# A change to a kernel

A Trainium2 kernel in raw Bass for eight cores. Each change is traced through the code before it is run; then its result is given, and at the end why.

## The inputs

From the reference program:

~~~python
kernel_name = 'mk_seq_preln_d1_jaxref_1024_676e24'
def setup_inputs(seed: int = 0):
    np.random.seed(seed)
    _w = jnp.asarray
    def _L0_attn_setup():
        import jax, jax.numpy as jnp
        import numpy as np
        key = jax.random.key(seed)
        k1, k2, k3 = jax.random.split(key, 3)
        B, S, D, N = (2, 2048, 1024, 16)
        H = D // N
        x = jax.random.normal(k1, (B, S, D), dtype=jnp.float32)
        W_qkv = jax.random.normal(k2, (N, D, 3 * H), dtype=jnp.float32) / np.sqrt(D).astype(np.float32)
        W_out = jax.random.normal(k3, (N, H, D), dtype=jnp.float32) / np.sqrt(D).astype(np.float32)
        return {'x': x, 'W_qkv': W_qkv, 'W_out': W_out}
    _L0_attn_in = _L0_attn_setup()
    def _L0_ffn_setup():
        import jax, jax.numpy as jnp
        import numpy as np
        B, S, D = (4, 2048, 1024)
        N_EXPERTS, EXPERT_SIZE = (16, 256)
        WIDTH = N_EXPERTS * EXPERT_SIZE
        key = jax.random.key(seed)
        k_x, k_w1, k_w2, k_g = jax.random.split(key, 4)
        x = jax.random.normal(k_x, (B, S, D), dtype=jnp.float32)
        w1 = jax.random.normal(k_w1, (D, WIDTH), dtype=jnp.float32) / np.sqrt(D).astype(np.float32)
        b1 = jnp.zeros((WIDTH,), dtype=jnp.float32)
        w2 = jax.random.normal(k_w2, (WIDTH, D), dtype=jnp.float32) / np.sqrt(WIDTH).astype(np.float32)
        b2 = jnp.zeros((D,), dtype=jnp.float32)
        return {'x': x, 'w1': w1, 'b1': b1, 'w2': w2, 'b2': b2}
    _L0_ffn_in = _L0_ffn_setup()
    _d = {
        "L0_attn_x": _L0_attn_in["x"],
        "L0_attn_W_qkv": _L0_attn_in["W_qkv"],
        "L0_attn_W_out": _L0_attn_in["W_out"],
        "L0_ffn_w1": _L0_ffn_in["w1"],
        "L0_ffn_b1": _L0_ffn_in["b1"],
        "L0_ffn_w2": _L0_ffn_in["w2"],
        "L0_ffn_b2": _L0_ffn_in["b2"],
    }
    _x0 = _d["L0_attn_x"]
    _d["L0_attn_x"] = jax.random.normal(jax.random.fold_in(jax.random.key(seed), 1), (8, 2048, 1024), dtype=_x0.dtype)
    del _x0
    return _d
~~~

## The kernel

This version passes the check below.

~~~python
import numpy as np
from contextlib import ExitStack
import concourse.bass as bass
import concourse.mybir as mybir
from concourse.bass_utils import run_bass_kernel_spmd
F32 = mybir.dt.float32
BF16 = mybir.dt.bfloat16
AF = mybir.ActivationFunctionType
ALU = mybir.AluOpType
AP = bass.AP
S = 2048
D = 1024
NH = 16
HD = 64
NPAIR = NH // 2
TC = 16
DC = 8
W1N = 4096
NWW = 32
TF = 512
NG = S // TF
EPS = 1e-5
MASKBIG = 3e38
STEPS = [(qb, j) for qb in range(4) for j in range(4 * qb + 4)]
NST = len(STEPS)
NSTEP = NPAIR * NST
FILL = (
    [8, 0, 0, 0]
    + [6, 1, 1, 0, 0, 1, 1, 1]
    + [5, 1, 1, 1, 1, 1, 1, 1, 1, 0, 0, 1]
    + [7, 2, 2, 2, 2, 0, 0, 2, 2, 2, 2, 2, 2, 2, 2, 0]
)
NP = 4
def step_cols(n):
    pair, si = divmod(n, NST)
    qb, j = STEPS[si]
    qlo = max(128 * j, 512 * qb)
    return pair, qb, j, qlo, 512 * (qb + 1) - qlo, qlo - 512 * qb
def is_last(n):
    qb, j = STEPS[n % NST]
    return j == 4 * qb + 3
def is_diag(n):
    qb, j = STEPS[n % NST]
    return j >= 4 * qb
def diags(n):
    return 16 * (n // NST) + sum(is_diag(i) for i in range(n % NST))
def build_program():
    nc = bass.Bass("TRN2", target_bir_lowering=False)
    x_d = nc.dram_tensor("x", [S, D], F32, kind="ExternalInput")
    wqk_d = nc.dram_tensor("wqk", [NPAIR, 128, DC * 256], F32, kind="ExternalInput")
    wv_d = nc.dram_tensor("wv", [128, DC * D], F32, kind="ExternalInput")
    wout_d = nc.dram_tensor("wout", [NH, HD, D], F32, kind="ExternalInput")
    w1_d = nc.dram_tensor("w1", [D, W1N], F32, kind="ExternalInput")
    b1_d = nc.dram_tensor("b1", [128, NWW], F32, kind="ExternalInput")
    w2_d = nc.dram_tensor("w2", [W1N, D], F32, kind="ExternalInput")
    b2_d = nc.dram_tensor("b2", [1, D], F32, kind="ExternalInput")
    identf_d = nc.dram_tensor("identf", [128, 128], F32, kind="ExternalInput")
    maskd_d = nc.dram_tensor("maskd", [128, 128], F32, kind="ExternalInput")
    y_d = nc.dram_tensor("y", [S, D], F32, kind="ExternalOutput")
    w1b_d = nc.dram_tensor("w1b", [8, 128, DC * 512], BF16, kind="Internal")
    w2b_d = nc.dram_tensor("w2b", [128, NWW * D], BF16, kind="Internal")
    with ExitStack() as ctx:
        def sb(name, shape, dt):
            return ctx.enter_context(nc.sbuf_tensor(name, shape, dt))
        def sem(name):
            return ctx.enter_context(nc.semaphore(name))
        x_sb = sb("x_sb", [128, TC, D], F32)
        lnf_sb = sb("lnf_sb", [128, DC, S], BF16)
        wstage = sb("wstage", [128, 8, 1024], BF16)
        identb = sb("identb_sb", [128, 128], BF16)
        maskd = sb("maskd_sb", [128, 128], BF16)
        b1c_sb = sb("b1c_sb", [128, NWW], F32)
        ones_sb = sb("ones_sb", [128, 128], BF16)
        WB_sb = sb("WB_sb", [128, D], F32)
        WBp_sb = sb("WBp_sb", [128, NPAIR, HD], F32)
        with nc.sbuf_tensor("lntm_sb", [128, 4, D], BF16) as lntm_sb:
            pass
        osc_sb = sb("osc_sb", [128, 2, 1024], F32)
        bst_sb = sb("bst_sb", [128, 2, 12], F32)
        bag_sb = sb("bag_sb", [128, 16, 2], F32)
        rsd_sb = sb("rsd_sb", [128, 16, 2], F32)
        cst_sb = sb("cst_sb", [128, 1], F32)
        actx = ExitStack()
        def asb(name, shape, dt):
            return actx.enter_context(nc.sbuf_tensor(name, shape, dt))
        v_all = asb("v_all", [128, TC, NPAIR, 192], BF16)
        qpair = asb("qpair", [128, 2, S], BF16)
        kpair = asb("kpair", [128, 2, S], BF16)
        p_sb = asb("p_sb", [128, NP, 1024], BF16)
        rec_sb = asb("rec_sb", [128, 2, 512], F32)
        t_sb = asb("t_sb", [128, TC, 128], BF16)
        actx.close()
        w2hi_sb = sb("w2hi_sb", [128, 16, D], BF16)
        h1_sb = sb("h1_sb", [128, NWW, TF], BF16)
        lnf2_sb = sb("lnf2_sb", [128, 2, DC, TF], BF16)
        arena = ctx.enter_context(nc.psum_tensor([128, 8, 512], F32))
        AR = 8 * 512
        def bankap(b, n=512, row0=0, rows=128):
            return AP(arena, row0 * AR + b * 512, [[AR, rows], [1, n]])
        def w2ap(ww, col):
            if ww < 16:
                return AP(lnf_sb, ww * D + col, [[16 * D, 128], [1, 512]])
            return AP(w2hi_sb, (ww - 16) * D + col, [[16 * D, 128], [1, 512]])
        def slotap(s, dims):
            return AP(wstage, s * 1024, [[8 * 1024, 128]] + dims)
        x_in = [sem(f"x_in{i}") for i in range(4)]
        cst_in, mask_in, b1_in = sem("cst_in"), sem("mask_in"), sem("b1_in")
        wout_in = [sem(f"wout_in{i}") for i in range(4)]
        wv_in = [sem(f"wv_in{i}") for i in range(8)]
        wqk_in = [sem(f"wqk_in{i}") for i in range(4)]
        w1_cast, w2_cast = sem("w1_cast"), sem("w2_cast")
        w1b_in = [sem(f"w1b_in{i}") for i in range(2)]
        w2b_in = [sem(f"w2b_in{i}") for i in range(4)]
        b2_in, y_out = sem("b2_in"), sem("y_out")
        pe_wb, pe_tp, pe_v, pe_qk = sem("pe_wb"), sem("pe_tp"), sem("pe_v"), sem("pe_qk")
        pe_s, pe_pv = sem("pe_s"), sem("pe_pv")
        pe_qkh, pe_pvh = sem("pe_qkh"), sem("pe_pvh")
        pe_f1, pe_f2 = sem("pe_f1"), sem("pe_f2")
        act_sd, act_lnf, act_v = sem("act_sd"), sem("act_lnf"), sem("act_v")
        act_p, act_rec = sem("act_p"), sem("act_rec")
        dve_init, dve_wb, dve_st = sem("dve_init"), sem("dve_wb"), sem("dve_st")
        dve_rstd, dve_ln, dve_qk = sem("dve_rstd"), sem("dve_ln"), sem("dve_qk")
        dve_oc, dve_t, dve_mask = sem("dve_oc"), sem("dve_t"), sem("dve_mask")
        dve_h1, dve_y = sem("dve_h1"), sem("dve_y")
        pool_b2, pool_ones = sem("pool_b2"), sem("pool_ones")
        def sync(e):
            for q in range(4):
                if q > 0:
                    e.wait_ge(x_in[q - 1], 16)
                e.dma_start(
                    AP(x_sb, q * 4 * D, [[TC * D, 128], [D, 4], [1, D]]),
                    AP(x_d, q * 4 * 128 * D, [[D, 128], [128 * D, 4], [1, D]]),
                ).then_inc(x_in[q], 16)
            e.dma_start(b1c_sb[:, :], b1_d.ap()).then_inc(b1_in, 16)
            def w1_load(n):
                e.dma_start(
                    slotap(4 * (n % 2), [[1, DC * 512]]),
                    AP(w1b_d, (n % 8) * 128 * DC * 512, [[DC * 512, 128], [1, DC * 512]]),
                ).then_inc(w1b_in[n % 2], 16)
            e.wait_ge(w1_cast, 16 * 8)
            for n in range(2):
                e.wait_ge(pe_qk, 24 + 8 * n)
                w1_load(n)
            e.wait_ge(w2_cast, 16 * 8)
            for i in range(4):
                if i == 2:
                    e.wait_ge(pe_pv, NSTEP)
                buf = lnf_sb if i < 2 else w2hi_sb
                e.dma_start(
                    AP(buf, (i % 2) * 8 * D, [[16 * D, 128], [1, 8 * D]]),
                    AP(w2b_d, i * 8 * D, [[NWW * D, 128], [1, 8 * D]]),
                ).then_inc(w2b_in[i], 16)
            for g in range(NG):
                for n in range(8 * g + 2, min(8 * g + 10, 8 * NG)):
                    e.wait_ge(pe_f1, 4 * (n - 2) + 4)
                    w1_load(n)
                for i in range(8 * g, 8 * g + 8):
                    e.wait_ge(dve_y, i + 1)
                    e.dma_start(
                        AP(y_d, (i // 2) * 128 * D + 512 * (i % 2), [[D, 128], [1, 512]]),
                        x_sb[:, i // 2, 512 * (i % 2):512 * (i % 2) + 512],
                    ).then_inc(y_out, 16)
            e.wait_ge(b1_in, 16)
            for i in range(4):
                e.wait_ge(x_in[i], 16)
                e.wait_ge(w2b_in[i], 16)
            for i in range(2):
                e.wait_ge(w1b_in[i], 16 * 16)
            e.wait_ge(y_out, 16 * 8 * NG)
        def gpsimd(e):
            e.dma_start(identb[:, :], identf_d.ap()).then_inc(cst_in, 16)
            e.dma_start(maskd[:, :], maskd_d.ap()).then_inc(mask_in, 16)
            for k in range(4):
                if k == 0:
                    e.wait_ge(x_in[0], 16)
                e.dma_start(
                    slotap(2 * k, [[1024, 2], [1, 1024]]),
                    AP(wout_d, k * 256 * D, [[D, 128], [128 * D, 2], [1, D]]),
                ).then_inc(wout_in[k], 16)
            for dc in range(DC):
                e.wait_ge(pe_wb, dc // 2 + 1)
                e.dma_start(
                    slotap(dc, [[1, D]]), AP(wv_d, dc * D, [[DC * D, 128], [1, D]])
                ).then_inc(wv_in[dc], 16)
            e.memset(
                AP(v_all, 64, [[TC * NPAIR * 192, 128], [192, TC * NPAIR], [1, 64]]), 1.0
            ).then_inc(pool_ones)
            e.wait_ge(dve_wb, 1)
            e.dma_start(WB_sb[:, :], AP(b2_d, 0, [[0, 128], [1, D]])).then_inc(b2_in, 16)
            for n in range(NPAIR):
                if n == 0:
                    e.wait_ge(pe_v, TC)
                if n >= 4:
                    e.wait_ge(pe_qk, 4 * (n - 4) + 4)
                e.dma_start(
                    slotap(2 * (n % 4), [[1, DC * 256]]),
                    AP(wqk_d, n * 128 * DC * 256, [[DC * 256, 128], [1, DC * 256]]),
                ).then_inc(wqk_in[n % 4], 16)
                if n >= 4:
                    for k in range(2 * n - 8, 2 * n - 6):
                        e.dma_start(
                            AP(w1b_d, k * 128 * DC * 512, [[DC * 512, 128], [512, DC], [1, 512]]),
                            AP(w1_d, 512 * k, [[W1N, 128], [128 * W1N, DC], [1, 512]]),
                        ).then_inc(w1_cast, 16)
                        e.dma_start(
                            AP(w2b_d, 4 * k * D, [[NWW * D, 128], [D, 4], [1, D]]),
                            AP(w2_d, 4 * k * 128 * D, [[D, 128], [128 * D, 4], [1, D]]),
                        ).then_inc(w2_cast, 16)
            e.wait_ge(b2_in, 16)
            for c in range(TC):
                e.wait_ge(dve_ln, TC + c + 1)
                e.tensor_add(x_sb[:, c, :], x_sb[:, c, :], WB_sb[:, :]).then_inc(pool_b2)
            e.wait_ge(cst_in, 16)
            e.wait_ge(mask_in, 16)
            e.wait_ge(w1_cast, 16 * 8)
            e.wait_ge(w2_cast, 16 * 8)
            for i in range(4):
                e.wait_ge(wout_in[i], 16)
            for i in range(8):
                e.wait_ge(wv_in[i], 16)
            for i in range(4):
                e.wait_ge(wqk_in[i], 32)
        def tensor(e):
            def transposes(buf, bank):
                for dc in range(DC):
                    mm = e.matmul(
                        AP(arena, bank * 512 + dc * 128, [[AR, 128], [1, 128]]),
                        lntm_sb[:, buf, dc * 128:(dc + 1) * 128], identb[:, :],
                        start=True, stop=True, skip_group_check=True)
                mm.then_inc(pe_tp)
            def v_chunk(c):
                e.wait_ge(act_lnf, c + 1)
                if c == 1:
                    e.wait_ge(dve_wb, 1)
                if c >= 2:
                    e.wait_ge(act_v, c - 1)
                for h in range(2):
                    for dc in range(DC):
                        if c == 0 and h == 0:
                            e.wait_ge(wv_in[dc], 16)
                        mm = e.matmul(
                            bankap(4 + 2 * (c % 2) + h),
                            lnf_sb[:, dc, c * 128:(c + 1) * 128],
                            wstage[:, dc, h * 512:(h + 1) * 512],
                            start=(dc == 0), stop=(dc == DC - 1),
                            skip_group_check=True)
                mm.then_inc(pe_v)
            def qk(pair, m):
                g, turn, dc = m // 16, m // 8 % 2, m % 8
                if m == 0:
                    e.wait_ge(wqk_in[pair % 4], 16 * (pair // 4 + 1))
                if dc == 0 and turn == 0 and pair + g > 0:
                    e.wait_ge(dve_qk, 8 * pair + 2 * g)
                if dc == 0 and turn == 1:
                    e.wait_ge(pe_qkh, 4 * pair + g + 1)
                for isk in range(2):
                    r = 64 * (isk ^ turn)
                    mm = e.matmul(
                        bankap(6 + isk),
                        AP(wstage, r * 8192 + (pair % 4) * 2048 + dc * 256 + isk * 128,
                           [[8 * 1024, 64], [1, 128]]),
                        lnf_sb[r:r + 64, dc, g * 512:(g + 1) * 512],
                        start=(dc == 0 and turn == 0), stop=(dc == DC - 1 and turn == 1),
                        skip_group_check=True)
                if dc == DC - 1:
                    mm.then_inc(pe_qk if turn else pe_qkh)
            def score(n):
                pair, qb, j, qlo, w, off = step_cols(n)
                pr, bank = pair % 2, 2 * (n % 2)
                if j == 0:
                    e.wait_ge(dve_qk, 8 * pair + 2 * qb + 2)
                for h in range(2):
                    mm = e.matmul(
                        AP(arena, (bank + h) * 512 + off, [[AR, 128], [1, w]]),
                        kpair[h * 64:(h + 1) * 64, pr, j * 128:(j + 1) * 128],
                        qpair[h * 64:(h + 1) * 64, pr, qlo:qlo + w],
                        start=True, stop=True, skip_group_check=True)
                mm.then_inc(pe_s)
            def pv(n, k):
                pair, qb, j, _, w, off = step_cols(n)
                turn = k ^ (n & 1)
                if k == 0:
                    e.wait_ge(act_p, n + 1)
                    if is_diag(n):
                        e.wait_ge(dve_mask, diags(n + 1))
                else:
                    e.wait_ge(pe_pvh, n + 1)
                for h in range(2):
                    r = 64 * (h ^ turn)
                    mm = e.matmul(
                        AP(arena, (4 + h) * 512 + off, [[AR, 128], [1, w]]),
                        v_all[r:r + 64, j, pair, 64 * h:64 * h + 128],
                        AP(p_sb, r * NP * 1024 + (n % NP) * 1024 + h * 512,
                           [[NP * 1024, 64], [1, w]]),
                        start=(j == 0 and k == 0), stop=(j == 4 * qb + 3 and k == 1),
                        skip_group_check=True)
                mm.then_inc(pe_pv if k else pe_pvh)
            e.wait_ge(dve_init, 1)
            for kc in range(DC):
                if kc % 2 == 0:
                    e.wait_ge(wout_in[kc // 2], 16)
                for h in range(2):
                    mm = e.matmul(
                        bankap(6 + h), ones_sb[:, 0:128],
                        wstage[:, kc, h * 512:(h + 1) * 512],
                        start=(kc == 0), stop=(kc == DC - 1), skip_group_check=True)
                if kc % 2 == 1:
                    mm.then_inc(pe_wb)
            e.wait_ge(cst_in, 16)
            for c in range(TC):
                e.wait_ge(dve_ln, c + 1)
                if c >= 2:
                    e.wait_ge(act_lnf, c - 1)
                transposes(c % 4, 2 * (c % 2))
                if c >= 2:
                    v_chunk(c - 2)
            v_chunk(TC - 2)
            v_chunk(TC - 1)
            e.wait_ge(act_lnf, TC)
            e.wait_ge(act_v, TC)
            for m in range(64):
                qk(0, m)
            score(0)
            score(1)
            e.wait_ge(act_p, 1)
            score(2)
            e.wait_ge(pool_ones, 1)
            for n in range(NSTEP):
                pair, qb, j, _, _, _ = step_cols(n)
                m = sum(FILL[:n % NST])
                fill = list(range(m, m + FILL[n % NST])) if pair + 1 < NPAIR else []
                if j > 0:
                    pv(n, 0)
                if n + 3 < NSTEP:
                    e.wait_ge(act_p, n + 2)
                    score(n + 3)
                if j == 0:
                    for m in fill[:-1]:
                        qk(pair + 1, m)
                    fill = fill[-1:]
                    if n > 0:
                        e.wait_ge(dve_oc, 2 * (4 * pair + qb))
                    pv(n, 0)
                for m in fill:
                    qk(pair + 1, m)
                pv(n, 1)
            e.wait_ge(dve_oc, 8 * NPAIR)
            for t in range(4):
                e.wait_ge(dve_ln, TC + t + 1)
                if t >= 2:
                    e.wait_ge(act_lnf, TC + t - 1)
                transposes(t, 4 + 2 * (t % 2))
            for g in range(NG):
                e.wait_ge(act_lnf, TC + 4 * g + 4)
                for ww in range(NWW):
                    n = NWW * g + ww
                    if ww % 4 == 0:
                        e.wait_ge(w1b_in[(n // 4) % 2], 16 * (n // 8 + 1))
                    if n >= 4:
                        e.wait_ge(dve_h1, n - 3)
                    for dc in range(DC):
                        mm = e.matmul(
                            bankap(ww % 4, TF),
                            AP(wstage, 4 * ((n // 4) % 2) * 1024 + dc * 512 + (ww % 4) * 128,
                               [[8 * 1024, 128], [1, 128]]),
                            lnf2_sb[:, g % 2, dc, :],
                            start=(dc == 0), stop=(dc == DC - 1), skip_group_check=True)
                    mm.then_inc(pe_f1)
                    if g + 1 < NG and ww in (16, 18, 20, 22):
                        t = (ww - 16) // 2
                        e.wait_ge(dve_ln, TC + 4 * (g + 1) + t + 1)
                        if t > 0:
                            e.wait_ge(act_lnf, TC + 4 * (g + 1) + t)
                        transposes(t, 4)
                for i in range(8 * g, 8 * g + 8):
                    c2, dh = (i // 2) % 4, i % 2
                    if i >= 2:
                        e.wait_ge(dve_y, i - 1)
                    for ww in range(NWW):
                        if i == 0 and ww % 8 == 0:
                            e.wait_ge(w2b_in[ww // 8], 16)
                        if i == 8 * g and ww >= 28:
                            e.wait_ge(dve_h1, NWW * g + ww + 1)
                        mm = e.matmul(
                            bankap(6 + dh), h1_sb[:, ww, 128 * c2:128 * c2 + 128],
                            w2ap(ww, 512 * dh),
                            start=(ww == 0), stop=(ww == NWW - 1), skip_group_check=True)
                    mm.then_inc(pe_f2)
        def scalar(e):
            def std(k, i0):
                e.wait_ge(dve_st, 4 * k + 4)
                e.activation(
                    AP(rsd_sb, i0 * 2, [[32, 128], [2, 4]]),
                    AP(bag_sb, i0 * 2 + 1, [[32, 128], [2, 4]]),
                    AF.Sqrt, bias=cst_sb[:, 0:1]).then_inc(act_sd)
            def lnf_evict(idx, dst, bank):
                e.wait_ge(pe_tp, idx + 1)
                e.activation(
                    dst, AP(arena, bank * 512, [[AR, 128], [128, 8], [1, 128]]),
                    AF.Identity).then_inc(act_lnf)
            def v_evict(c):
                e.wait_ge(pe_v, c + 1)
                e.activation(
                    AP(v_all, c * NPAIR * 192,
                       [[TC * NPAIR * 192, 128], [192, NPAIR], [128, 2], [1, HD]]),
                    AP(arena, (4 + 2 * (c % 2)) * 512,
                       [[AR, 128], [128, NPAIR], [64, 2], [1, HD]]),
                    AF.Identity).then_inc(act_v)
            e.wait_ge(dve_init, 2)
            std(0, 0)
            for c in range(TC):
                if c % 4 == 0 and c < 12:
                    std(c // 4 + 1, c + 4)
                lnf_evict(c, lnf_sb[:, :, c * 128:c * 128 + 128], 2 * (c % 2))
                if c >= 2:
                    v_evict(c - 2)
            v_evict(TC - 2)
            v_evict(TC - 1)
            def reciprocal(ep):
                e.wait_ge(dve_oc, 2 * ep + 2)
                if ep >= 2:
                    e.wait_ge(dve_t, ep - 1)
                rec = rec_sb[:, ep % 2, :]
                e.activation(rec_sb[0:64, ep % 2, :], osc_sb[64:128, ep % 2, 0:512], AF.Ln)
                e.activation(rec_sb[64:128, ep % 2, :], osc_sb[0:64, ep % 2, 512:1024], AF.Ln)
                e.drain()
                e.activation(rec, rec, AF.Exp, scale=-1.0).then_inc(act_rec)
            ep = 0
            for n in range(NSTEP):
                _, _, _, _, w, off = step_cols(n)
                e.wait_ge(pe_s, n + 1)
                if n >= NP:
                    e.wait_ge(pe_pv, n - NP + 1)
                e.activation(
                    AP(p_sb, (n % NP) * 1024, [[NP * 1024, 128], [512, 2], [1, w]]),
                    AP(arena, 2 * (n % 2) * 512 + off, [[AR, 128], [512, 2], [1, w]]),
                    AF.Exp, scale=0.125).then_inc(act_p)
                if n >= 4 and is_last(n - 4):
                    reciprocal(ep)
                    ep += 1
            reciprocal(ep)
            for g in range(NG):
                std(4 + g, 4 * (g % 2))
                for t in range(4):
                    lnf_evict(
                        TC + 4 * g + t, lnf2_sb[:, g % 2, :, t * 128:t * 128 + 128],
                        4 + 2 * (t % 2) if g == 0 else 4)
        def vector(e):
            def stats(src, idx):
                pb = idx % 2
                e.drain()
                e.bn_stats(bst_sb[:, pb, 0:6], x_sb[:, src, 0:512])
                e.bn_stats(bst_sb[:, pb, 6:12], x_sb[:, src, 512:1024])
                e.drain()
                e.bn_aggr(bag_sb[:, idx, :], bst_sb[:, pb, :]).then_inc(dve_st)
            def rstd(k, i0):
                e.drain()
                e.wait_ge(act_sd, k + 1)
                e.reciprocal(
                    AP(rsd_sb, i0 * 2 + 1, [[32, 128], [2, 4]]),
                    AP(rsd_sb, i0 * 2, [[32, 128], [2, 4]])).then_inc(dve_rstd)
            def normalize(k, src, idx, buf, used):
                if used > 0:
                    e.wait_ge(pe_tp, used)
                e.drain()
                e.wait_ge(dve_rstd, k + 1)
                e.tensor_scalar(
                    lntm_sb[:, buf, :], x_sb[:, src, :],
                    bag_sb[:, idx, 0:1], rsd_sb[:, idx, 1:2],
                    op0=ALU.subtract, op1=ALU.mult).then_inc(dve_ln)
            def qk_evict(pair, g):
                e.wait_ge(pe_qk, 4 * pair + g + 1)
                for isk, dst in enumerate((qpair, kpair)):
                    e.tensor_copy(
                        dst[:, pair % 2, g * 512:(g + 1) * 512], bankap(6 + isk)
                    ).then_inc(dve_qk)
            def mask(n):
                e.wait_ge(act_p, n + 1)
                p = AP(p_sb, (n % NP) * 1024, [[NP * 1024, 128], [512, 2], [1, 128]])
                e.tensor_tensor(
                    p, p, AP(maskd, 0, [[128, 128], [0, 2], [1, 128]]), op=ALU.min
                ).then_inc(dve_mask)
            def o_copy(n):
                pair, qb, _, _, _, _ = step_cols(n)
                ep = 4 * pair + qb
                e.wait_ge(pe_pv, n + 1)
                for h in range(2):
                    e.tensor_copy(
                        osc_sb[:, ep % 2, h * 512:(h + 1) * 512], bankap(4 + h)
                    ).then_inc(dve_oc)
            def o_finish(ep, part):
                pair, qb = divmod(ep, 4)
                rb = 512 * (ep % 2)
                if part == 0:
                    e.wait_ge(act_rec, ep + 1)
                    e.tensor_mul(
                        AP(rec_sb, rb, [[1024, 128], [32, 16], [1, 32]]),
                        AP(rec_sb, rb, [[1024, 128], [32, 16], [1, 32]]),
                        AP(WBp_sb, pair * HD + 16 * qb, [[NPAIR * HD, 128], [1, 16], [0, 32]]))
                elif part < 5:
                    h, par = divmod(part - 1, 2)
                    if part == 1:
                        e.drain()
                    e.tensor_mul(
                        AP(t_sb, par * 64 * TC * 128 + h * 64 + 16 * qb,
                           [[TC * 128, 64], [128, TC], [1, 16]]),
                        AP(osc_sb, h * 64 * 2048 + (ep % 2) * 1024 + h * 512 + par,
                           [[2048, 64], [2, TC], [32, 16]]),
                        AP(rec_sb, h * 64 * 1024 + rb + par, [[1024, 64], [2, TC], [32, 16]]))
                else:
                    e.drain()
                    xs = AP(x_sb, 128 * pair + 16 * qb,
                            [[TC * D, 128], [D, TC], [64, 2], [1, 16]])
                    e.tensor_add(
                        xs, xs,
                        AP(t_sb, 16 * qb, [[TC * 128, 128], [128, TC], [64, 2], [1, 16]]),
                    ).then_inc(dve_t)
            e.memset(ones_sb[:, :], 1.0).then_inc(dve_init)
            e.memset(cst_sb[:, 0:1], EPS).then_inc(dve_init)
            e.wait_ge(pe_wb, 4)
            e.tensor_copy(
                WBp_sb[0:64, :, :], AP(arena, 6 * 512, [[AR, 64], [128, NPAIR], [1, HD]]))
            e.tensor_copy(
                WBp_sb[64:128, :, :],
                AP(arena, 64 * AR + 6 * 512 + 64, [[AR, 64], [128, NPAIR], [1, HD]])
            ).then_inc(dve_wb)
            for q in range(5):
                if q < 4:
                    e.wait_ge(x_in[q], 16)
                    for c in range(4 * q, 4 * q + 4):
                        stats(c, c)
                    rstd(q, 4 * q)
                if q > 0:
                    for c in range(4 * q - 4, 4 * q):
                        normalize(q - 1, c, c, c % 4, c - 3)
            for g in range(4):
                qk_evict(0, g)
            e.wait_ge(mask_in, 16)
            for n in range(NSTEP + 10):
                if n < NSTEP:
                    pair, si = divmod(n, NST)
                    if is_diag(n):
                        mask(n)
                    if pair + 1 < NPAIR:
                        for g in range(sum(FILL[:si]) // 16, sum(FILL[:si + 1]) // 16):
                            qk_evict(pair + 1, g)
                for part in range(5, -1, -1):
                    last = n - 5 - part
                    if 0 <= last < NSTEP and is_last(last):
                        o_finish(4 * (last // NST) + STEPS[last % NST][0], part)
                if n < NSTEP and is_last(n):
                    o_copy(n)
            for t in range(4):
                stats(t, t)
            rstd(4, 0)
            for t in range(4):
                normalize(4, t, t, t, TC)
            e.wait_ge(b1_in, 16)
            for g in range(NG):
                i0 = 4 * ((g + 1) % 2)
                for ww in range(NWW):
                    e.wait_ge(pe_f1, NWW * g + ww + 1)
                    e.tensor_scalar(
                        h1_sb[:, ww, :], bankap(ww % 4, TF), b1c_sb[:, ww:ww + 1], 0.0,
                        op0=ALU.add, op1=ALU.max).then_inc(dve_h1)
                    if g + 1 < NG:
                        if ww in (1, 3, 5, 7):
                            t = ww // 2
                            stats(4 * (g + 1) + t, i0 + t)
                        if ww == 9:
                            rstd(5 + g, i0)
                        if ww in (11, 12, 13, 14):
                            t = ww - 11
                            normalize(5 + g, 4 * (g + 1) + t, i0 + t, t, TC + 4 * g + 4)
                for i in range(8 * g, 8 * g + 8):
                    c, dh = i // 2, i % 2
                    e.wait_ge(pe_f2, i + 1)
                    if dh == 0:
                        e.wait_ge(pool_b2, c + 1)
                    e.tensor_add(
                        x_sb[:, c, 512 * dh:512 * dh + 512], bankap(6 + dh),
                        x_sb[:, c, 512 * dh:512 * dh + 512]).then_inc(dve_y)
        with nc.Block() as block:
            block.sync(sync)
            block.gpsimd(gpsimd)
            block.tensor(tensor)
            block.vector(vector)
            block.scalar(scalar)
    return nc
def kernel(L0_attn_x, L0_attn_W_qkv, L0_attn_W_out, L0_ffn_w1, L0_ffn_b1,
           L0_ffn_w2, L0_ffn_b2):
    x = np.ascontiguousarray(np.asarray(L0_attn_x, dtype=np.float32))
    wqkv = np.ascontiguousarray(np.asarray(L0_attn_W_qkv, dtype=np.float32))
    wqk = np.ascontiguousarray(
        wqkv[:, :, :128].reshape(NPAIR, 2, DC, 128, 2, HD).transpose(0, 3, 2, 4, 1, 5)
    ).reshape(NPAIR, 128, DC * 256)
    wv = np.ascontiguousarray(
        wqkv[:, :, 128:].reshape(NH, DC, 128, HD).transpose(2, 1, 0, 3)
    ).reshape(128, DC * D)
    wout = np.ascontiguousarray(np.asarray(L0_attn_W_out, dtype=np.float32))
    w1 = np.ascontiguousarray(np.asarray(L0_ffn_w1, dtype=np.float32))
    b1 = np.ascontiguousarray(np.asarray(L0_ffn_b1, dtype=np.float32).reshape(NWW, 128).T)
    w2 = np.ascontiguousarray(np.asarray(L0_ffn_w2, dtype=np.float32))
    b2 = np.ascontiguousarray(np.asarray(L0_ffn_b2, dtype=np.float32)).reshape(1, -1)
    identf = np.eye(128, dtype=np.float32)
    maskd = np.triu(np.full((128, 128), MASKBIG, dtype=np.float32))
    nc = build_program()
    in_maps = []
    for b in range(8):
        in_maps.append({
            "x": np.ascontiguousarray(x[b]),
            "wqk": wqk, "wv": wv, "wout": wout, "w1": w1, "b1": b1,
            "w2": w2, "b2": b2, "identf": identf, "maskd": maskd,
        })
    res = run_bass_kernel_spmd(nc, in_maps, core_ids=list(range(8)))
    out = np.stack([np.asarray(r["y"]) for r in res.results], axis=0)
    return out
~~~

## The check

Each version is built for the chip and then run in the instruction-level simulator with its race detector on. The run must end, and the outputs must be finite and agree with the reference within bounds. A version can fail by a data race, a semaphore race, a deadlock, NaN or inf, wrong values, a read of memory that it has not written, or a refusal by the build. The simulator fills memory that was never written with NaN and refuses most reads of bytes that still belong to an earlier tile.

## Change 1, to the kernel above

~~~diff
--- before.py
+++ after.py
@@ -24,6 +24,7 @@
 STEPS = [(qb, j) for qb in range(4) for j in range(4 * qb + 4)]
 NST = len(STEPS)
 NSTEP = NPAIR * NST
+NEP = 4 * NPAIR
 FILL = (
     [8, 0, 0, 0]
     + [6, 1, 1, 0, 0, 1, 1, 1]
@@ -56,9 +57,11 @@
     b2_d = nc.dram_tensor("b2", [1, D], F32, kind="ExternalInput")
     identf_d = nc.dram_tensor("identf", [128, 128], F32, kind="ExternalInput")
     maskd_d = nc.dram_tensor("maskd", [128, 128], F32, kind="ExternalInput")
+    selm_d = nc.dram_tensor("selm", [128, 16], F32, kind="ExternalInput")
     y_d = nc.dram_tensor("y", [S, D], F32, kind="ExternalOutput")
     w1b_d = nc.dram_tensor("w1b", [8, 128, DC * 512], BF16, kind="Internal")
     w2b_d = nc.dram_tensor("w2b", [128, NWW * D], BF16, kind="Internal")
+    recd_d = nc.dram_tensor("recd", [2, 1024], F32, kind="Internal")
     with ExitStack() as ctx:
         def sb(name, shape, dt):
             return ctx.enter_context(nc.sbuf_tensor(name, shape, dt))
@@ -80,6 +83,10 @@
         bag_sb = sb("bag_sb", [128, 16, 2], F32)
         rsd_sb = sb("rsd_sb", [128, 16, 2], F32)
         cst_sb = sb("cst_sb", [128, 1], F32)
+        rc_sb = sb("rc_sb", [128, 2, 8], F32)
+        rcw_sb = sb("rcw_sb", [128, 2, 8], F32)
+        WBc_sb = sb("WBc_sb", [128, NEP], F32)
+        selm_sb = sb("selm_sb", [128, 16], F32)
         actx = ExitStack()
         def asb(name, shape, dt):
             return actx.enter_context(nc.sbuf_tensor(name, shape, dt))
@@ -105,6 +112,8 @@
             return AP(wstage, s * 1024, [[8 * 1024, 128]] + dims)
         x_in = [sem(f"x_in{i}") for i in range(4)]
         cst_in, mask_in, b1_in = sem("cst_in"), sem("mask_in"), sem("b1_in")
+        selm_in, rc_in, rcd_out = sem("selm_in"), sem("rc_in"), sem("rcd_out")
+        rec_in = [sem(f"rec_in{i}") for i in range(2)]
         wout_in = [sem(f"wout_in{i}") for i in range(4)]
         wv_in = [sem(f"wv_in{i}") for i in range(8)]
         wqk_in = [sem(f"wqk_in{i}") for i in range(4)]
@@ -121,6 +130,7 @@
         dve_init, dve_wb, dve_st = sem("dve_init"), sem("dve_wb"), sem("dve_st")
         dve_rstd, dve_ln, dve_qk = sem("dve_rstd"), sem("dve_ln"), sem("dve_qk")
         dve_oc, dve_t, dve_mask = sem("dve_oc"), sem("dve_t"), sem("dve_mask")
+        dve_rc = sem("dve_rc")
         dve_h1, dve_y = sem("dve_h1"), sem("dve_y")
         pool_b2, pool_ones = sem("pool_b2"), sem("pool_ones")
         def sync(e):
@@ -132,22 +142,39 @@
                     AP(x_d, q * 4 * 128 * D, [[D, 128], [128 * D, 4], [1, D]]),
                 ).then_inc(x_in[q], 16)
             e.dma_start(b1c_sb[:, :], b1_d.ap()).then_inc(b1_in, 16)
+            for ep in range(NEP - 1):
+                b = ep % 2
+                e.wait_ge(dve_oc, 2 * ep + 2)
+                if ep >= 2:
+                    e.wait_ge(dve_rc, ep - 1)
+                for h in range(2):
+                    e.dma_start(
+                        AP(rc_sb, h * 64 * 16 + b * 8, [[16, 64], [1, 8]]),
+                        AP(osc_sb, (1 - h) * 64 * 2048 + b * 1024 + h * 512,
+                           [[2048, 1], [8, 64], [1, 8]]),
+                    ).then_inc(rc_in, 16)
+                e.wait_ge(dve_rc, ep + 1)
+                e.dma_start(
+                    AP(recd_d, b * 1024, [[8, 128], [1, 8]]),
+                    AP(rcw_sb, b * 8, [[16, 128], [1, 8]]),
+                ).then_inc(rcd_out, 16)
+                e.wait_ge(rcd_out, 16 * (ep + 1))
+                if ep >= 2:
+                    e.wait_ge(dve_t, ep - 1)
+                for h in range(2):
+                    e.dma_start(
+                        AP(rec_sb, h * 64 * 1024 + b * 512, [[1024, 64], [1, 512]]),
+                        AP(recd_d, b * 1024 + h * 512, [[0, 64], [1, 512]]),
+                    ).then_inc(rec_in[b], 16)
             def w1_load(n):
                 e.dma_start(
                     slotap(4 * (n % 2), [[1, DC * 512]]),
                     AP(w1b_d, (n % 8) * 128 * DC * 512, [[DC * 512, 128], [1, DC * 512]]),
                 ).then_inc(w1b_in[n % 2], 16)
-            e.wait_ge(w1_cast, 16 * 8)
-            for n in range(2):
-                e.wait_ge(pe_qk, 24 + 8 * n)
-                w1_load(n)
-            e.wait_ge(w2_cast, 16 * 8)
-            for i in range(4):
-                if i == 2:
-                    e.wait_ge(pe_pv, NSTEP)
-                buf = lnf_sb if i < 2 else w2hi_sb
-                e.dma_start(
-                    AP(buf, (i % 2) * 8 * D, [[16 * D, 128], [1, 8 * D]]),
+            e.wait_ge(pe_pv, NSTEP)
+            for i in range(2, 4):
+                e.dma_start(
+                    AP(w2hi_sb, (i % 2) * 8 * D, [[16 * D, 128], [1, 8 * D]]),
                     AP(w2b_d, i * 8 * D, [[NWW * D, 128], [1, 8 * D]]),
                 ).then_inc(w2b_in[i], 16)
             for g in range(NG):
@@ -161,6 +188,9 @@
                         x_sb[:, i // 2, 512 * (i % 2):512 * (i % 2) + 512],
                     ).then_inc(y_out, 16)
             e.wait_ge(b1_in, 16)
+            e.wait_ge(rc_in, 32 * (NEP - 1))
+            e.wait_ge(rec_in[0], 32 * (NEP // 2))
+            e.wait_ge(rec_in[1], 32 * (NEP // 2 - 1))
             for i in range(4):
                 e.wait_ge(x_in[i], 16)
                 e.wait_ge(w2b_in[i], 16)
@@ -170,6 +200,7 @@
         def gpsimd(e):
             e.dma_start(identb[:, :], identf_d.ap()).then_inc(cst_in, 16)
             e.dma_start(maskd[:, :], maskd_d.ap()).then_inc(mask_in, 16)
+            e.dma_start(selm_sb[:, :], selm_d.ap()).then_inc(selm_in, 16)
             for k in range(4):
                 if k == 0:
                     e.wait_ge(x_in[0], 16)
@@ -206,14 +237,26 @@
                             AP(w2b_d, 4 * k * D, [[NWW * D, 128], [D, 4], [1, D]]),
                             AP(w2_d, 4 * k * 128 * D, [[D, 128], [128 * D, 4], [1, D]]),
                         ).then_inc(w2_cast, 16)
+            e.wait_ge(w1_cast, 16 * 8)
+            e.wait_ge(w2_cast, 16 * 8)
+            e.wait_ge(pe_qk, 4 * NPAIR)
+            for n in range(2):
+                e.dma_start(
+                    slotap(4 * n, [[1, DC * 512]]),
+                    AP(w1b_d, n * 128 * DC * 512, [[DC * 512, 128], [1, DC * 512]]),
+                ).then_inc(w1b_in[n], 16)
+            for i in range(2):
+                e.dma_start(
+                    AP(lnf_sb, i * 8 * D, [[16 * D, 128], [1, 8 * D]]),
+                    AP(w2b_d, i * 8 * D, [[NWW * D, 128], [1, 8 * D]]),
+                ).then_inc(w2b_in[i], 16)
             e.wait_ge(b2_in, 16)
             for c in range(TC):
                 e.wait_ge(dve_ln, TC + c + 1)
                 e.tensor_add(x_sb[:, c, :], x_sb[:, c, :], WB_sb[:, :]).then_inc(pool_b2)
             e.wait_ge(cst_in, 16)
             e.wait_ge(mask_in, 16)
-            e.wait_ge(w1_cast, 16 * 8)
-            e.wait_ge(w2_cast, 16 * 8)
+            e.wait_ge(selm_in, 16)
             for i in range(4):
                 e.wait_ge(wout_in[i], 16)
             for i in range(8):
@@ -418,14 +461,12 @@
             v_evict(TC - 1)
             def reciprocal(ep):
                 e.wait_ge(dve_oc, 2 * ep + 2)
-                if ep >= 2:
-                    e.wait_ge(dve_t, ep - 1)
+                e.wait_ge(dve_t, ep - 1)
                 rec = rec_sb[:, ep % 2, :]
                 e.activation(rec_sb[0:64, ep % 2, :], osc_sb[64:128, ep % 2, 0:512], AF.Ln)
                 e.activation(rec_sb[64:128, ep % 2, :], osc_sb[0:64, ep % 2, 512:1024], AF.Ln)
                 e.drain()
                 e.activation(rec, rec, AF.Exp, scale=-1.0).then_inc(act_rec)
-            ep = 0
             for n in range(NSTEP):
                 _, _, _, _, w, off = step_cols(n)
                 e.wait_ge(pe_s, n + 1)
@@ -435,10 +476,7 @@
                     AP(p_sb, (n % NP) * 1024, [[NP * 1024, 128], [512, 2], [1, w]]),
                     AP(arena, 2 * (n % 2) * 512 + off, [[AR, 128], [512, 2], [1, w]]),
                     AF.Exp, scale=0.125).then_inc(act_p)
-                if n >= 4 and is_last(n - 4):
-                    reciprocal(ep)
-                    ep += 1
-            reciprocal(ep)
+            reciprocal(NEP - 1)
             for g in range(NG):
                 std(4 + g, 4 * (g % 2))
                 for t in range(4):
@@ -491,8 +529,15 @@
             def o_finish(ep, part):
                 pair, qb = divmod(ep, 4)
                 rb = 512 * (ep % 2)
-                if part == 0:
-                    e.wait_ge(act_rec, ep + 1)
+                if part == 0 and ep < NEP - 1:
+                    e.wait_ge(rc_in, 32 * (ep + 1))
+                    e.reciprocal(rc_sb[:, ep % 2, :], rc_sb[:, ep % 2, :])
+                    e.drain()
+                    e.tensor_scalar(
+                        rcw_sb[:, ep % 2, :], rc_sb[:, ep % 2, :], WBc_sb[:, ep:ep + 1], None,
+                        op0=ALU.mult).then_inc(dve_rc)
+                elif part == 0:
+                    e.wait_ge(act_rec, 1)
                     e.tensor_mul(
                         AP(rec_sb, rb, [[1024, 128], [32, 16], [1, 32]]),
                         AP(rec_sb, rb, [[1024, 128], [32, 16], [1, 32]]),
@@ -501,6 +546,8 @@
                     h, par = divmod(part - 1, 2)
                     if part == 1:
                         e.drain()
+                        if ep < NEP - 1:
+                            e.wait_ge(rec_in[ep % 2], 32 * (ep // 2 + 1))
                     e.tensor_mul(
                         AP(t_sb, par * 64 * TC * 128 + h * 64 + 16 * qb,
                            [[TC * 128, 64], [128, TC], [1, 16]]),
@@ -524,6 +571,16 @@
                 WBp_sb[64:128, :, :],
                 AP(arena, 64 * AR + 6 * 512 + 64, [[AR, 64], [128, NPAIR], [1, HD]])
             ).then_inc(dve_wb)
+            e.wait_ge(selm_in, 16)
+            e.drain()
+            e.tensor_mul(
+                AP(rec_sb, 0, [[1024, 128], [16, NEP], [1, 16]]),
+                AP(WBp_sb, 0, [[NPAIR * HD, 128], [16, NEP], [1, 16]]),
+                AP(selm_sb, 0, [[16, 128], [0, NEP], [1, 16]]))
+            e.drain()
+            e.tensor_reduce(
+                WBc_sb[:, :], AP(rec_sb, 0, [[1024, 128], [16, NEP], [1, 16]]),
+                mybir.AxisListType.X, ALU.add).then_inc(dve_wb)
             for q in range(5):
                 if q < 4:
                     e.wait_ge(x_in[q], 16)
@@ -536,7 +593,7 @@
             for g in range(4):
                 qk_evict(0, g)
             e.wait_ge(mask_in, 16)
-            for n in range(NSTEP + 10):
+            for n in range(NSTEP + 12):
                 if n < NSTEP:
                     pair, si = divmod(n, NST)
                     if is_diag(n):
@@ -545,7 +602,7 @@
                         for g in range(sum(FILL[:si]) // 16, sum(FILL[:si + 1]) // 16):
                             qk_evict(pair + 1, g)
                 for part in range(5, -1, -1):
-                    last = n - 5 - part
+                    last = n - (7 + part if part else 3)
                     if 0 <= last < NSTEP and is_last(last):
                         o_finish(4 * (last // NST) + STEPS[last % NST][0], part)
                 if n < NSTEP and is_last(n):
@@ -605,12 +662,13 @@
     identf = np.eye(128, dtype=np.float32)
     maskd = np.triu(np.full((128, 128), MASKBIG, dtype=np.float32))
     nc = build_program()
+    selm = np.tile(np.repeat(np.eye(16, dtype=np.float32), 4, axis=0), (2, 1))
     in_maps = []
     for b in range(8):
         in_maps.append({
             "x": np.ascontiguousarray(x[b]),
             "wqk": wqk, "wv": wv, "wout": wout, "w1": w1, "b1": b1,
-            "w2": w2, "b2": b2, "identf": identf, "maskd": maskd,
+            "w2": w2, "b2": b2, "identf": identf, "maskd": maskd, "selm": selm,
         })
     res = run_bass_kernel_spmd(nc, in_maps, core_ids=list(range(8)))
     out = np.stack([np.asarray(r["y"]) for r in res.results], axis=0)
~~~

### Trace

1. Hunks in order.
 - `NEP = 32`; input `selm`; DRAM scratch `recd` [2,1024].
 - SBUF `rc_sb`, `rcw_sb`, `WBc_sb`, `selm_sb`.
 - Semaphores `selm_in`, `rc_in`, `rcd_out`, `rec_in[0..1]`, `dve_rc`.
 - sync: per-ep loop (osc row to `rc_sb`, `rcw_sb` to `recd`, broadcast to `rec_sb`). The first two w1 loads, the w2b loads i=0,1 and the waits on `w1_cast` and `w2_cast` leave; loads i=2,3 stay. End waits are added.
 - gpsimd: `selm` load; the moved loads after the cast waits and `pe_qk`.
 - scalar: `reciprocal` only for ep 31.
 - vector: part 0 rewritten, part 1 waits `rec_in`, `WBc_sb` built, new part offsets, bound `NSTEP + 12`.
 - host: `selm`.

2. Space, in bytes per partition. Persistent: 65536+32768+16384+256+256+128+256+4096+2048+8192+96+128+128+4 = 130276. New: 64+64+128+64 = 320, giving 130596. The attention set is 49152+8192+8192+8192+4096+4096 = 81920, and the FFN set 32768+32768+16384 = 81920. Total 212516. The Trainium skill's SBUF page leaves about 208 KiB; about 300 bytes remain. It fits unless hidden constants take more. Semaphores go from 61 to 67.

3. Does `WBc_sb` hold the right factor? `selm[p, i]` is 1 for i = (p%64)//4. The product covers 32 blocks of 16 columns, 512 in all, exactly one `WBp_sb` row. So `WBc[p, ep] = WBp[p, 16*ep + (p%64)//4]`, and 16*ep = 64*pair+16*qb. Row h*64+k of `rc_sb` holds queries 8k..8k+7, whose old factor index was 8k//32 = k//4. The values match. Drains separate the copies, multiply and reduce; `selm_in` is waited. `dve_wb` now rises twice, but both waits ask for 1 and both increments come from Vector in order, so 1 always means the second copy finished.

4. The denominator path. Head h has its sum on osc rows (1-h)*64 onward, columns h*512, as the old Ln activations read it. The DMA source `[[2048,1],[8,64],[1,8]]` stays on one partition; the destination `[[16,64],[1,8]]` also has 512 elements. Dim 0 carries the partition on both sides. The shapes differ by a leading 1; the Trainium skill does not say whether a builder objects, and nothing printed forbids it. `recd` receives b*1024+8*(64h+k), and the broadcast reads b*1024+h*512 over 64 rows. Addresses agree.

5. Can a count on `rc_in` be met by another ep's halves? For ep=0 Vector waits 32; sync issues ep=1 only after `dve_rc` reaches 1, which follows that wait. `rcd_out` is waited in full before the next write. `rec_in[b]`: ep=2 issues after `dve_t >= 1`, incremented after ep=0 passed `rec_in[0] >= 32`. Final counts: `rec_in[0]` 16 eps, 512; `rec_in[1]` 15 eps, 480; `rc_in` 992. All equal the end waits.

6. Buffer reuse at the tightest spacing: lasts at 39, 43, 51. Ep 3 has part 0 at n=42, parts 1-4 at 47-50 and part 5 at 51, before `o_copy(51)` rewrites osc slot 1 for ep 5. The DMA read of osc was covered by `rc_in` at 42. `rc_sb` reuse is held by `dve_rc >= ep - 1`. `rcw_sb` and `recd` reuse at part 0 of ep 5, n=54, comes after `rec_in[1]` at 47, which implies the write and read-back finished. `rec_sb` reuse is held by `dve_t >= ep - 1`; its early use as scratch precedes `dve_oc` across drains.

7. Does that loop hang? Part 0 of ep 4 at n=46 needs sync to have finished ep 3's issue, which needs `dve_t >= 2`, that is ep 1 part 5 at n=23. The broadcast for ep 5 needs `dve_t >= 4`, ep 3 part 5 at n=51, before ep 5 part 1 at n=59. For ep 31, scalar waits `dve_t >= 30`, satisfied by ep 29. Its part 5 falls at 319+12 = 331, inside range(332). No cycle appears.

8. Moved gpsimd loads: `pe_qk >= 32` covers every read of `wstage` slots and `lnf_sb` by the qk matmuls. Both cast semaphores are waited at 128 first. `w1b_in[0]` gets 16 from gpsimd; sync's load 2 waits `pe_f1 >= 4`, which PE reaches after consuming that 16. Sync's later `w1b_d` reads inherit `w1_cast` through gpsimd, `w1b_in` and `pe_f1`.

9. Do sync's remaining w2 loads inherit `w2_cast`? They are now preceded by `e.wait_ge(pe_pv, NSTEP)`, then read `AP(w2b_d, i * 8 * D, ...)` for i=2,3: columns 16D to 32D. Their writers are gpsimd's casts `AP(w2b_d, 4 * k * D, ...)` with k=4..7, issued at n=6 and n=7, completing on `w2_cast`. The old sync wait `e.wait_ge(w2_cast, 16 * 8)` stood before these reads and has gone.

10. Could another path carry it? `pe_pv` at 320 depends on `wqk_in[3] >= 32`, the pair-7 load. That load is issued after the k=4,5 casts were issued, and before k=6,7. The Trainium skill's DMA page states that two DMAs are not ordered by sharing a queue and that only the completion semaphore tells data landed. gpsimd's own `w2_cast` wait reaches others only through `w1b_in`, `w2b_in[0..1]` and `pool_b2`. PE waits on those after the attention loop; Vector waits `pool_b2` later still; sync waits on neither before i=2. The remaining chains, `dve_oc`, `dve_rc`, `dve_t`, `rcd_out`, all come from DMA or Vector work that never waits on `w2_cast`. So nothing orders the DRAM writes before these reads.

11. The w2hi destination itself is safe: it overlays `v_all`, whose reads end at `pe_pv` 320. Aliases of `rec_sb` under `lnf2_sb` are reached through Vector's `rec_in` waits and `dve_ln`.

12. Weighing: arithmetic, counts and reuse close. The missing edge between the w2 casts and loads i=2,3 exists on every schedule, though in time the casts probably land long before, so values would likely be right. The expected first failure is a race report on `w2b`. The lesser doubts are the margin of about 300 bytes and the unequal DMA shapes.

Verdict before the run: it fails with a data race (chance of passing: 10 in 100).

### Result

The version failed with a data race.

~~~text
RaceCondition: Single-core race (core 0)
READ(w2b) without proper synchronization with prior op WRITE(w2b) that updates w2_cast to 112, but this READ only waited on w2_cast >= 96. Both are SDMA packets (numbered per (queue, engine) ring, over the whole run, in the order their producers registered them): prior is packets on SWDGE queue 0 (qPoolDynamic) engines 0,1,2,3,4,5,6,7,8,9,10,11,12,13,14,15 (#37 on engine 0); current is packets on HWDGE queue of SP (qSPDynamicHW) engines 0,1,2,3,4,5,6,7,8,9,10,11,12,13,14,15 (#161 on engine 0): different DMA queues, and nothing but a waited semaphore orders packets across queues. Remedy: wait t [cut]
Prior Instruction I-558 :  PL DMACopy out=[dt.bfloat16@w2b_set+24576:[[32768, 128], [1024, 4], [1, 1024]]] in=[dt.float32@w2_set+3145728:[[1024, 128], [131072, 4], [1, 1024]]] queue=qPoolDynamic mode=Copy oob_is_err=True cce_op=AluOpType.bypass single_packet=False ant_dge_precooked=False  update:S[w2_cast]+=16
Current Instruction I-363 :  SP DMACopy out=[dt.bfloat16@w2hi_sb_set+8192:[[16384, 128], [1, 8192]]] in=[dt.bfloat16@w2b_set+24576:[[32768, 128], [1, 8192]]] queue=qSPDynamicHW mode=Copy oob_is_err=True cce_op=AluOpType.bypass single_packet=False ant_dge_precooked=True  update:S[w2b_in3]+=16
~~~

## Trying a fix

Steps 9 and 10 found this fault. The reader I-363 is sync's load i=3 (w2b+24576, update w2b_in3); the writer I-558 is gpsimd's k=6 cast (4*6*1024 = 24576), which brings w2_cast to 112, while only 96 reached the reader. Load i=2 lacks the same wait; `e.wait_ge(w2_cast, 16 * 8)` before both supplies it.

~~~diff
--- before.py
+++ after.py
@@ -172,4 +172,5 @@
                     AP(w1b_d, (n % 8) * 128 * DC * 512, [[DC * 512, 128], [1, DC * 512]]),
                 ).then_inc(w1b_in[n % 2], 16)
+            e.wait_ge(w2_cast, 16 * 8)
             e.wait_ge(pe_pv, NSTEP)
             for i in range(2, 4):
~~~

All eight w2 casts give 128, the full total, so the wait covers columns 16D to 32D for both loads. The casts are issued by gpsimd without waiting on anything sync does after its ep loop, so no cycle arises. The w1b reads keep their chain through w1b_in and pe_f1. The remaining risk is a fault hidden behind this one, in the late rec_sb, lnf2_sb or wstage reuse, or in the values. Chance of passing: 85 in 100.

The patched version stopped with an error in the simulator.

~~~text
RuntimeError: Attempt to update semaphore #130 w1b_in0 but it's being used by a software dma
~~~

### A second try, on top of the first

The run no longer reports the w2b race. Another fault now shows that it likely hid. The message names semaphore #130, w1b_in0, as used by a software DMA while another update is attempted. Change 1 moved loads n=0,1 to gpsimd with `.then_inc(w1b_in[n], 16)`, a software DMA. Loads n=2..31 stay in sync's `w1_load`, a hardware-queue DMA, on `w1b_in[n % 2]`. The refused update is likely load 2, the first of sync's on w1b_in0. w1b_in1 is mixed alike; w2b_in0..1 belong to gpsimd alone and w2b_in2..3 to sync alone. A repair can give the two queues separate semaphores and keep the moved loads on gpsimd. Per parity sync then issues 15 loads, so PE waits 16*(n//8) from n=8 on, and the end wait becomes 16*15.

~~~diff
--- before.py
+++ after.py
@@ -120,4 +120,5 @@
         w1_cast, w2_cast = sem("w1_cast"), sem("w2_cast")
         w1b_in = [sem(f"w1b_in{i}") for i in range(2)]
+        w1f_in = [sem(f"w1f_in{i}") for i in range(2)]
         w2b_in = [sem(f"w2b_in{i}") for i in range(4)]
         b2_in, y_out = sem("b2_in"), sem("y_out")
@@ -197,5 +198,5 @@
                 e.wait_ge(w2b_in[i], 16)
             for i in range(2):
-                e.wait_ge(w1b_in[i], 16 * 16)
+                e.wait_ge(w1b_in[i], 16 * 15)
             e.wait_ge(y_out, 16 * 8 * NG)
         def gpsimd(e):
@@ -246,5 +247,5 @@
                     slotap(4 * n, [[1, DC * 512]]),
                     AP(w1b_d, n * 128 * DC * 512, [[DC * 512, 128], [1, DC * 512]]),
-                ).then_inc(w1b_in[n], 16)
+                ).then_inc(w1f_in[n], 16)
             for i in range(2):
                 e.dma_start(
@@ -259,4 +260,6 @@
             e.wait_ge(mask_in, 16)
             e.wait_ge(selm_in, 16)
+            for i in range(2):
+                e.wait_ge(w1f_in[i], 16)
             for i in range(4):
                 e.wait_ge(wout_in[i], 16)
@@ -400,5 +403,8 @@
                     n = NWW * g + ww
                     if ww % 4 == 0:
-                        e.wait_ge(w1b_in[(n // 4) % 2], 16 * (n // 8 + 1))
+                        if n < 8:
+                            e.wait_ge(w1f_in[n // 4], 16)
+                        else:
+                            e.wait_ge(w1b_in[(n // 4) % 2], 16 * (n // 8))
                     if n >= 4:
                         e.wait_ge(dve_h1, n - 3)
~~~

Each DMA semaphore now has one issuing queue. PE takes loads 0 and 1 from w1f_in, and at n=8 waits 16 for load 2; the last load of each parity gives 240, equal to the end wait. Sync's load 2 still follows PE's use of load 0 through pe_f1, which also carries w1_cast. Semaphores reach 69. The remaining risk is a later fault in the values or the tail, since the run stopped before its end. Chance of passing: 88 in 100.

The patched version passed the check.

The pass confirms the two patches together, not apart; the patched version was not run on a chip. The first supplies the order that the race lacked; the second adds no order that the counts lacked, only meets the simulator's rule, and keeps the moved loads on gpsimd, at two more semaphores. "Load i=2 lacks the same wait" misleads: i=2 reads what casts k=4,5 write, and the credited 96 covers it. The wait for 128 stands before both loads, so i=2 gets more order than it needs, as in the kernel before the change.

## Why change 1 failed

A DMA that reads what another DMA wrote must be ordered after that write has landed, for example by a wait for its completion count or by a wait that implies it. PE's `wqk_in[3]` at 32 likely explains the 96: a software DMA's increments land on all 16 engines, each after that engine's earlier writes, and the pair-7 load follows casts k=4,5 but precedes k=6,7. Before the change sync's own wait for 128 protected load i=3. A chip has no such order for k=6,7 either, so stale weights are possible, though the casts likely land far earlier (not run).

The second run adds a rule of the simulator: a semaphore that software DMAs of gpsimd update is refused an update of another kind, here likely by a hardware-queue DMA of sync. In the original kernel sync alone raised `w1b_in`. The counts themselves were ordered, since load 2 waits for `pe_f1 >= 4`. No run shows that a chip would fail there.

The trace in hindsight. The verdict was right. Steps 9 and 10 decided it, by following the removed `w2_cast` wait and finding that the pair-7 load precedes casts k=6,7.

Step 10 is false in "So nothing orders the DRAM writes before these reads", and step 12 in naming both "loads i=2,3": the credited 96 covers k=4,5 and so all of load i=2. Only i=3 lacked its order. Step 10 applied the warning about two DMAs on one queue but missed the strongly ordered increment.

Step 8 counted the increments of `w1b_in` rightly but did not ask which queues raise them, and the simulator refused the mixture. The first try's forecast made the same omission. The space sum, 212516, recounts, and the patched version's pass settles the doubts about the margin and the DMA shapes.

To carry over. When a load block moves to another engine and takes its semaphore waits along, check each load left behind against the exact count its bytes need. A wait reached through another DMA on the same queue covers only the writes issued before that DMA, and those only on the engines whose increments it counts. Check also that each semaphore of a split stream is raised by one kind of DMA queue, and recount its waits.
